# DLRM tower: regroup the small tables by vocabulary size with 10 or 8 rows per block, load and sum them slot by slot, and reshape the id, block and row layouts to match

A Trainium2 kernel in raw Bass, reviewed for correctness before it was run.

## The reference

~~~python
import numpy as np
import jax
import jax.numpy as jnp
def _softmax(x, axis=-1):
    return jax.nn.softmax(x, axis=axis)
def _gelu(x):
    return jax.nn.gelu(x, approximate=True)
def _silu(x):
    return jax.nn.silu(x)
def _sigmoid(x):
    return jax.nn.sigmoid(x)
def _layernorm(x, axis=-1, eps=1e-05):
    m = jnp.mean(x, axis=axis, keepdims=True)
    v = jnp.var(x, axis=axis, keepdims=True)
    return (x - m) / jnp.sqrt(v + eps)
def _scatter_add(tgt, idx, src, axis=0):
    return tgt.at[idx].add(src)
def _segment_sum(src, seg, n):
    return jax.ops.segment_sum(src, seg, n)
kernel_name = 'mk_dlrm_tower_d1_rec_r8_a3cba7'
def setup_inputs(seed: int=0):
    np.random.seed(seed)
    _w = jnp.asarray
    def _rec_inputs():
        import jax
        import jax.numpy as jnp
        _tk = jax.random.key(seed)
        dense_ctx = jax.random.normal(jax.random.fold_in(_tk, 190), (2048, 16), jnp.float32)
        ids = jnp.stack([jax.random.randint(jax.random.fold_in(_tk, 200 + f), (2048,), 0, v, jnp.int32) for f, v in enumerate([1000, 12500, 125000, 1250, 12500, 1250, 1250, 1000, 1000, 1250, 12500, 1250, 125000, 1000, 125000, 1000, 1250, 1250, 1000, 1000, 1000, 1250, 1250, 12500, 1000, 1250, 1000, 1000, 12500, 12500, 1000, 1250])], axis=1)
        tbl_0 = 0.05 * jax.random.normal(jax.random.fold_in(_tk, 500 + 0), (1000, 64), jnp.float32)
        tbl_1 = 0.05 * jax.random.normal(jax.random.fold_in(_tk, 500 + 1), (12500, 64), jnp.float32)
        tbl_2 = 0.05 * jax.random.normal(jax.random.fold_in(_tk, 500 + 2), (125000, 64), jnp.float32)
        tbl_3 = 0.05 * jax.random.normal(jax.random.fold_in(_tk, 500 + 3), (1250, 64), jnp.float32)
        tbl_4 = 0.05 * jax.random.normal(jax.random.fold_in(_tk, 500 + 4), (12500, 64), jnp.float32)
        tbl_5 = 0.05 * jax.random.normal(jax.random.fold_in(_tk, 500 + 5), (1250, 64), jnp.float32)
        tbl_6 = 0.05 * jax.random.normal(jax.random.fold_in(_tk, 500 + 6), (1250, 64), jnp.float32)
        tbl_7 = 0.05 * jax.random.normal(jax.random.fold_in(_tk, 500 + 7), (1000, 64), jnp.float32)
        tbl_8 = 0.05 * jax.random.normal(jax.random.fold_in(_tk, 500 + 8), (1000, 64), jnp.float32)
        tbl_9 = 0.05 * jax.random.normal(jax.random.fold_in(_tk, 500 + 9), (1250, 64), jnp.float32)
        tbl_10 = 0.05 * jax.random.normal(jax.random.fold_in(_tk, 500 + 10), (12500, 64), jnp.float32)
        tbl_11 = 0.05 * jax.random.normal(jax.random.fold_in(_tk, 500 + 11), (1250, 64), jnp.float32)
        tbl_12 = 0.05 * jax.random.normal(jax.random.fold_in(_tk, 500 + 12), (125000, 64), jnp.float32)
        tbl_13 = 0.05 * jax.random.normal(jax.random.fold_in(_tk, 500 + 13), (1000, 64), jnp.float32)
        tbl_14 = 0.05 * jax.random.normal(jax.random.fold_in(_tk, 500 + 14), (125000, 64), jnp.float32)
        tbl_15 = 0.05 * jax.random.normal(jax.random.fold_in(_tk, 500 + 15), (1000, 64), jnp.float32)
        tbl_16 = 0.05 * jax.random.normal(jax.random.fold_in(_tk, 500 + 16), (1250, 64), jnp.float32)
        tbl_17 = 0.05 * jax.random.normal(jax.random.fold_in(_tk, 500 + 17), (1250, 64), jnp.float32)
        tbl_18 = 0.05 * jax.random.normal(jax.random.fold_in(_tk, 500 + 18), (1000, 64), jnp.float32)
        tbl_19 = 0.05 * jax.random.normal(jax.random.fold_in(_tk, 500 + 19), (1000, 64), jnp.float32)
        tbl_20 = 0.05 * jax.random.normal(jax.random.fold_in(_tk, 500 + 20), (1000, 64), jnp.float32)
        tbl_21 = 0.05 * jax.random.normal(jax.random.fold_in(_tk, 500 + 21), (1250, 64), jnp.float32)
        tbl_22 = 0.05 * jax.random.normal(jax.random.fold_in(_tk, 500 + 22), (1250, 64), jnp.float32)
        tbl_23 = 0.05 * jax.random.normal(jax.random.fold_in(_tk, 500 + 23), (12500, 64), jnp.float32)
        tbl_24 = 0.05 * jax.random.normal(jax.random.fold_in(_tk, 500 + 24), (1000, 64), jnp.float32)
        tbl_25 = 0.05 * jax.random.normal(jax.random.fold_in(_tk, 500 + 25), (1250, 64), jnp.float32)
        tbl_26 = 0.05 * jax.random.normal(jax.random.fold_in(_tk, 500 + 26), (1000, 64), jnp.float32)
        tbl_27 = 0.05 * jax.random.normal(jax.random.fold_in(_tk, 500 + 27), (1000, 64), jnp.float32)
        tbl_28 = 0.05 * jax.random.normal(jax.random.fold_in(_tk, 500 + 28), (12500, 64), jnp.float32)
        tbl_29 = 0.05 * jax.random.normal(jax.random.fold_in(_tk, 500 + 29), (12500, 64), jnp.float32)
        tbl_30 = 0.05 * jax.random.normal(jax.random.fold_in(_tk, 500 + 30), (1000, 64), jnp.float32)
        tbl_31 = 0.05 * jax.random.normal(jax.random.fold_in(_tk, 500 + 31), (1250, 64), jnp.float32)
        _rk = jax.random.fold_in(_tk, 7)
        W_top1 = 0.0441942 * jax.random.normal(jax.random.fold_in(_tk, 801), (512, 512), jnp.float32)
        W_top2 = 0.0441942 * jax.random.normal(jax.random.fold_in(_tk, 802), (512, 256), jnp.float32)
        W_top3 = 0.0625 * jax.random.normal(jax.random.fold_in(_tk, 803), (256, 1), jnp.float32)
        b_top1 = jnp.zeros((512,), jnp.float32)
        b_top2 = jnp.zeros((256,), jnp.float32)
        return (dense_ctx, ids, tbl_0, tbl_1, tbl_2, tbl_3, tbl_4, tbl_5, tbl_6, tbl_7, tbl_8, tbl_9, tbl_10, tbl_11, tbl_12, tbl_13, tbl_14, tbl_15, tbl_16, tbl_17, tbl_18, tbl_19, tbl_20, tbl_21, tbl_22, tbl_23, tbl_24, tbl_25, tbl_26, tbl_27, tbl_28, tbl_29, tbl_30, tbl_31, W_top1, b_top1, W_top2, b_top2, W_top3)
    dense_ctx, ids, tbl_0, tbl_1, tbl_2, tbl_3, tbl_4, tbl_5, tbl_6, tbl_7, tbl_8, tbl_9, tbl_10, tbl_11, tbl_12, tbl_13, tbl_14, tbl_15, tbl_16, tbl_17, tbl_18, tbl_19, tbl_20, tbl_21, tbl_22, tbl_23, tbl_24, tbl_25, tbl_26, tbl_27, tbl_28, tbl_29, tbl_30, tbl_31, W_top1, b_top1, W_top2, b_top2, W_top3 = _rec_inputs()
    def _L0_rec_setup():
        import jax, jax.numpy as jnp
        import numpy as np
        NUM_FIELDS = 32
        BATCH = 2048
        EMBED_DIM = 64
        _pairs = np.array([(i, j) for i in range(NUM_FIELDS - 1) for j in range(i + 1, NUM_FIELDS)], dtype=np.int32)
        ROW = jnp.asarray(_pairs[:, 0])
        COL = jnp.asarray(_pairs[:, 1])
        key = jax.random.key(seed)
        x = jax.random.normal(key, (BATCH, NUM_FIELDS, EMBED_DIM), dtype=jnp.float32)
        return {'x': x}
    _L0_rec_all = _L0_rec_setup()
    _L0_rec_in = {k: v for k, v in _L0_rec_all.items() if k in ()}
    del _L0_rec_all
    return {'dense_ctx': dense_ctx, 'ids': ids, 'tbl_0': tbl_0, 'tbl_1': tbl_1, 'tbl_2': tbl_2, 'tbl_3': tbl_3, 'tbl_4': tbl_4, 'tbl_5': tbl_5, 'tbl_6': tbl_6, 'tbl_7': tbl_7, 'tbl_8': tbl_8, 'tbl_9': tbl_9, 'tbl_10': tbl_10, 'tbl_11': tbl_11, 'tbl_12': tbl_12, 'tbl_13': tbl_13, 'tbl_14': tbl_14, 'tbl_15': tbl_15, 'tbl_16': tbl_16, 'tbl_17': tbl_17, 'tbl_18': tbl_18, 'tbl_19': tbl_19, 'tbl_20': tbl_20, 'tbl_21': tbl_21, 'tbl_22': tbl_22, 'tbl_23': tbl_23, 'tbl_24': tbl_24, 'tbl_25': tbl_25, 'tbl_26': tbl_26, 'tbl_27': tbl_27, 'tbl_28': tbl_28, 'tbl_29': tbl_29, 'tbl_30': tbl_30, 'tbl_31': tbl_31, 'W_top1': W_top1, 'b_top1': b_top1, 'W_top2': W_top2, 'b_top2': b_top2, 'W_top3': W_top3}
def reference(dense_ctx, ids, tbl_0, tbl_1, tbl_2, tbl_3, tbl_4, tbl_5, tbl_6, tbl_7, tbl_8, tbl_9, tbl_10, tbl_11, tbl_12, tbl_13, tbl_14, tbl_15, tbl_16, tbl_17, tbl_18, tbl_19, tbl_20, tbl_21, tbl_22, tbl_23, tbl_24, tbl_25, tbl_26, tbl_27, tbl_28, tbl_29, tbl_30, tbl_31, W_top1, b_top1, W_top2, b_top2, W_top3):
    import jax
    import jax.numpy as jnp
    def _L0_rec_ref(x):
        import jax, jax.numpy as jnp
        import numpy as np
        NUM_FIELDS = 32
        BATCH = 2048
        EMBED_DIM = 64
        _pairs = np.array([(i, j) for i in range(NUM_FIELDS - 1) for j in range(i + 1, NUM_FIELDS)], dtype=np.int32)
        ROW = jnp.asarray(_pairs[:, 0])
        COL = jnp.asarray(_pairs[:, 1])
        s = jnp.sum(x, axis=-1)
        return s[:, ROW] * s[:, COL]
    e = jnp.stack([tbl_0[ids[:, 0]], tbl_1[ids[:, 1]], tbl_2[ids[:, 2]], tbl_3[ids[:, 3]], tbl_4[ids[:, 4]], tbl_5[ids[:, 5]], tbl_6[ids[:, 6]], tbl_7[ids[:, 7]], tbl_8[ids[:, 8]], tbl_9[ids[:, 9]], tbl_10[ids[:, 10]], tbl_11[ids[:, 11]], tbl_12[ids[:, 12]], tbl_13[ids[:, 13]], tbl_14[ids[:, 14]], tbl_15[ids[:, 15]], tbl_16[ids[:, 16]], tbl_17[ids[:, 17]], tbl_18[ids[:, 18]], tbl_19[ids[:, 19]], tbl_20[ids[:, 20]], tbl_21[ids[:, 21]], tbl_22[ids[:, 22]], tbl_23[ids[:, 23]], tbl_24[ids[:, 24]], tbl_25[ids[:, 25]], tbl_26[ids[:, 26]], tbl_27[ids[:, 27]], tbl_28[ids[:, 28]], tbl_29[ids[:, 29]], tbl_30[ids[:, 30]], tbl_31[ids[:, 31]]], axis=1)
    z = _L0_rec_ref(e)
    z = z.reshape(z.shape[0], -1)
    h = jnp.concatenate([z, dense_ctx], axis=1)
    h = jnp.maximum(h @ W_top1 + b_top1, 0.0)
    h = jnp.maximum(h @ W_top2 + b_top2, 0.0)
    y = h @ W_top3
    return y
_drawn_inputs = setup_inputs
def setup_inputs(seed=0):
    import zlib
    import numpy as np
    out = dict(_drawn_inputs(seed))
    spreads = {'b_top1': (0.0, 0.1), 'b_top2': (0.0, 0.1)}
    factors = {}
    for name, (base, spread) in spreads.items():
        noise = np.random.default_rng([zlib.crc32(name.encode()), seed]).standard_normal(out[name].shape)
        drawn = base * np.exp(spread * noise) if base else spread * noise
        out[name] = jnp.asarray(drawn.astype(out[name].dtype))
    for name, factor in factors.items():
        out[name] = (out[name] * factor).astype(out[name].dtype)
    return out
~~~

## The kernel before

This version passed the check below.

~~~python
from contextlib import ExitStack
import concourse.bass as bass
import numpy as np
from concourse import mybir
P = 128
BATCH, FIELDS, DIM = 2048, 32, 64
VOCAB = [1000, 12500, 125000, 1250, 12500, 1250, 1250, 1000, 1000, 1250, 12500, 1250, 125000, 1000, 125000, 1000,
         1250, 1250, 1000, 1000, 1000, 1250, 1250, 12500, 1000, 1250, 1000, 1000, 12500, 12500, 1000, 1250]
GATHERED = [f for v in (125000, 12500) for f in range(FIELDS) if VOCAB[f] == v]
SMALL = [f for v in (1250, 1000) for f in range(FIELDS) if VOCAB[f] == v]
NG, NS = len(GATHERED), len(SMALL)
DENSE = 16
PAIRS = [(i, j) for i in range(FIELDS - 1) for j in range(i + 1, FIELDS)]
H1, H2 = 512, 256
CHUNKS = BATCH // P
TILE_CHUNKS = 2
TB = TILE_CHUNKS * P
TILES = BATCH // TB
TURNS = TILES // 2
ROWS_PER_PARTITION = 10
R = ROWS_PER_PARTITION
PARTS = 3
STRIPS = 4
STRIP = P // STRIPS
PACKS = (NS + STRIPS - 1) // STRIPS
SLOTS = STRIPS * PACKS
PAIRS_OF_PACKS = PACKS // 2
PLACE = {f: n for n, f in enumerate(GATHERED + SMALL)}
SUMROWS = PARTS * FIELDS
KT = H1 // P
NT2 = H2 // P
PAIR_ROWS_LAST = len(PAIRS) - (KT - 1) * P
GATHERS = NG * TILE_CHUNKS
GROUPS = 3
PER_GROUP = GATHERS // GROUPS
BROADCASTS = STRIPS + STRIPS
ROUND = 12582912.0
BF16_ONE = np.uint16(0x3F80)
def constants():
    gather_rows = np.zeros((P, PACKS, SUMROWS))
    for s in range(NS):
        g, q = divmod(s, PACKS)
        for part in range(PARTS):
            for r in range(R):
                gather_rows[g * STRIP + part * R + r, q, part * FIELDS + NG + s] = 1
    pair = np.zeros((P, KT, 2, P))
    for n, ij in enumerate(PAIRS):
        for side in range(2):
            for part in range(PARTS):
                pair[part * FIELDS + PLACE[ij[side]], n // P, side, n % P] = 1
    ones = np.concatenate([gather_rows.reshape(P, -1), pair.reshape(P, -1), np.eye(P)], axis=1)
    counters = np.zeros((P, 2), np.float32)
    counters[:, 0] = np.arange(P)
    x = np.arange(P) % STRIP
    counters[:, 1] = np.where(x < PARTS * R, x % R, -1)
    return ones.astype(np.uint16) * BF16_ONE, counters
def dlrm_tower(nc, ids_rows, ids_slots, dense_t, small_tables, tables, W1, b1, W2, b2, W3, ones, counters, out):
    fp32, bf16, i32 = mybir.dt.float32, mybir.dt.bfloat16, mybir.dt.int32
    ALU, ACT, AX = mybir.AluOpType, mybir.ActivationFunctionType, mybir.AxisListType
    ctx = ExitStack()
    with ctx:
        def sb(name, shape, dt):
            return ctx.enter_context(nc.sbuf_tensor(name, shape, dt))
        def pb(name):
            return ctx.enter_context(nc.psum_tensor(name, [P, 512], fp32))
        def sem(name):
            return ctx.enter_context(nc.semaphore(name))
        ones_sb = sb("ones_sb", list(ones.shape), bf16)
        sel_rows = ones_sb[:, 0:PACKS * SUMROWS].rearrange("p (q m) -> p q m", q=PACKS)
        sel_pair = ones_sb[0:SUMROWS, PACKS * SUMROWS:PACKS * SUMROWS + KT * 2 * P].rearrange(
            "p (k s m) -> p k s m", k=KT, s=2)
        ident = ones_sb[:, PACKS * SUMROWS + KT * 2 * P:]
        count_sb = sb("count_sb", [P, 2], fp32)
        block_of_p, row_of_p = count_sb[:, 0:1], count_sb[:, 1:2]
        W1_sb = sb("W1_sb", [P, KT, H1], fp32)
        W2_sb = sb("W2_sb", [P, KT, H2], fp32)
        W3_sb = sb("W3_sb", [P, NT2], fp32)
        b1_sb = sb("b1_sb", [P, KT], fp32)
        b2_sb = sb("b2_sb", [P, NT2], fp32)
        rows = sb("rows", [P, PACKS, STRIPS * R * DIM], fp32)
        sums = sb("sums", [P, SLOTS, R], fp32)
        rest = sb("rest", [P, 2, SLOTS, R], fp32)
        sum_parts = sb("sum_parts", [P, SLOTS, STRIP], bf16)
        number = sb("number", [P, SLOTS * BATCH // P], i32)
        scaled = sb("scaled", [P, SLOTS * BATCH // P], fp32)
        block = sb("block", [P, SLOTS * BATCH // P], fp32)
        block_bf = sb("block_bf", [P, SLOTS * BATCH // P], bf16)
        row_bf = sb("row_bf", [P, SLOTS * BATCH // P], bf16)
        blocks_dram = nc.dram_tensor("blocks_dram", [TILES, SLOTS * TB], bf16).ap()
        row_dram = nc.dram_tensor("row_dram", [TILES, SLOTS * TB], bf16).ap()
        block_all = sb("block_all", [P, 2, SLOTS * TB], bf16)
        row_all = sb("row_all", [P, 2, PACKS, TB], bf16)
        onehot = sb("onehot", [P, 2, SLOTS, TB], bf16)
        picked = sb("picked", [P, 2, PACKS, TB], bf16)
        index = sb("index", [P, 2, TILE_CHUNKS, FIELDS], i32)
        gathered = sb("gathered", [P, 2, GATHERS, DIM], fp32)
        gsum = sb("gsum", [P, 2, NG, TILE_CHUNKS], fp32)
        grest = sb("grest", [P, 2, 2, NG, TILE_CHUNKS], fp32)
        gparts = sb("gparts", [P, 2, TILE_CHUNKS, PARTS, FIELDS], bf16)
        sums_t = sb("sums_t", [SUMROWS, 2, TB], bf16)
        right = sb("right", [P, 2, 2, TB], fp32)
        z = sb("z", [P, 2, KT, TB], fp32)
        h1 = sb("h1", [P, KT, TB], fp32)
        h2 = sb("h2", [P, NT2, TB], fp32)
        y_all = sb("y_all", [P, CHUNKS], fp32)
        ps_look = [pb("ps_look0"), pb("ps_look1")]
        ps_s = pb("ps_s")
        ps_left, ps_right = pb("ps_left"), pb("ps_right")
        ps_h1 = [pb("ps_h1a"), pb("ps_h1b")]
        ps_h2 = pb("ps_h2")
        ps_sum = ps_s[0:SUMROWS, 0:TB]
        ps_second = [ps_h2[:, 0:TB], ps_h1[0][:, 0:TB]]
        ps_y = ps_h1[1][:, 0:TILE_CHUNKS]
        ids_in = sem("ids_in")
        const_in = sem("const_in")
        count_in = sem("count_in")
        weights_in = sem("weights_in")
        bias_in = sem("bias_in")
        table_in = [sem(f"table_in{q}") for q in range(PACKS)]
        blocks_found = sem("blocks_found")
        blocks_stored = sem("blocks_stored")
        broadcast_in = [sem(f"broadcast_in{b}") for b in range(2)]
        index_in = [sem(f"index_in{b}") for b in range(2)]
        dense_in = [sem(f"dense_in{b}") for b in range(2)]
        gather_in = [[sem(f"gather_in{b}{g}") for g in range(GROUPS)] for b in range(2)]
        dve_step = sem("dve_step")
        tables_split = sem("tables_split")
        onehot_built = sem("onehot_built")
        looked_up = sem("looked_up")
        row_picked = sem("row_picked")
        gather_summed = sem("gather_summed")
        gather_split = sem("gather_split")
        sums_in_psum = sem("sums_in_psum")
        sums_copied = sem("sums_copied")
        pairs_in_psum = sem("pairs_in_psum")
        right_copied = sem("right_copied")
        z_ready = sem("z_ready")
        h1_in_psum = sem("h1_in_psum")
        h1_ready = sem("h1_ready")
        h2_in_psum = sem("h2_in_psum")
        h2_ready = sem("h2_ready")
        y_in_psum = sem("y_in_psum")
        y_free = sem("y_free")
        out_written = sem("out_written")
        def load_pack(eng, q):
            w = R * DIM
            for g in range(STRIPS):
                eng.dma_start(rows[:, q, g * w:(g + 1) * w], small_tables[q, :, g * w:(g + 1) * w]
                              ).then_inc(table_in[q], 16)
        bl = ctx.enter_context(nc.Block())
        @bl.sync
        def _(sp):
            def load_tile(t, b):
                w = PACKS * TB
                for g in range(STRIPS):
                    sp.dma_start(block_all[:, b, g * w:(g + 1) * w],
                                 blocks_dram[bass.ds(t, 1), g * w:(g + 1) * w].broadcast_to([P, w])
                                 ).then_inc(broadcast_in[b], 16)
            def load_rows(t, b):
                for g in range(STRIPS):
                    sp.dma_start(row_all[g * STRIP:(g + 1) * STRIP, b, :, :].rearrange("p q n -> p (q n)"),
                                 row_dram[bass.ds(t, 1), g * PACKS * TB:(g + 1) * PACKS * TB]
                                 .broadcast_to([STRIP, PACKS * TB])).then_inc(broadcast_in[b], 16)
            def load_index(t, b):
                sp.dma_start(index[:, b, :, :], ids_rows[:, bass.ds(t * TILE_CHUNKS, TILE_CHUNKS), :]
                             ).then_inc(index_in[b], 16)
            def load_dense(t, b):
                sp.dma_start(z[PAIR_ROWS_LAST:P, b, KT - 1, :], dense_t[:, bass.ds(t * TB, TB)]
                             ).then_inc(dense_in[b], 16)
            sp.dma_start(number[:, :], ids_slots).then_inc(ids_in, 16)
            load_index(0, 0)
            sp.dma_start(count_sb[:, :], counters).then_inc(count_in, 16)
            load_pack(sp, 0)
            sp.wait_ge(blocks_found, 2)
            sp.dma_start(blocks_dram.rearrange("t n -> (t n)").rearrange("(p x) -> p x", p=P), block_bf[:, :]
                         ).then_inc(blocks_stored, 16)
            sp.dma_start(row_dram.rearrange("t n -> (t n)").rearrange("(p x) -> p x", p=P), row_bf[:, :]
                         ).then_inc(blocks_stored, 16)
            load_pack(sp, 1)
            sp.wait_ge(blocks_stored, 32)
            load_tile(0, 0)
            load_rows(0, 0)
            for q in range(2, PACKS):
                load_pack(sp, q)
            load_index(1, 1)
            load_dense(0, 0)
            for k in range(KT):
                sp.dma_start(W1_sb[:, k, :], W1[k * P:(k + 1) * P, :]).then_inc(weights_in, 16)
            load_tile(1, 1)
            load_rows(1, 1)
            load_dense(1, 1)
            sp.dma_start(W2_sb[:, :, :], W2.rearrange("(k p) n -> p k n", p=P)).then_inc(weights_in, 16)
            with sp.Fori(0, TURNS - 1) as turn:
                for b in range(2):
                    t = turn * 2 + b
                    sp.wait_ge(onehot_built, t + 1)
                    load_tile(t + 2, b)
                    sp.wait_ge(row_picked, t * PAIRS_OF_PACKS + PAIRS_OF_PACKS)
                    load_rows(t + 2, b)
                    sp.wait_ge(gather_summed, t * GROUPS + GROUPS)
                    load_index(t + 2, b)
                    sp.wait_ge(h1_in_psum, t * 2 + 2)
                    load_dense(t + 2, b)
            sp.wait_ge(y_free, TILES + 1)
            sp.dma_start(out, y_all[:, :]).then_inc(out_written, 16)
            sp.wait_ge(out_written, 16)
        @bl.gpsimd
        def _(pool):
            for t in range(TILES):
                b = t % 2
                pool.wait_ge(index_in[b], 16 * (t // 2 + 1))
                for n in range(GATHERS):
                    f, c = divmod(n, TILE_CHUNKS)
                    if t >= 2 and n % PER_GROUP == 0:
                        pool.wait_ge(gather_summed, (t - 2) * GROUPS + n // PER_GROUP + 1)
                    pool.indirect_dma_start(
                        gathered[:, b, n, :], None, tables[GATHERED[f]],
                        bass.IndirectOffsetOnAxis(index[:, b, c, GATHERED[f]:GATHERED[f] + 1], 0)
                    ).then_inc(gather_in[b][n // PER_GROUP], 16)
        @bl.scalar
        def _(act):
            act.wait_ge(table_in[0], 16 * STRIPS)
            act.dma_start(ones_sb[:, :], ones.bitcast(bf16)).then_inc(const_in, 16)
            act.dma_start(b1_sb[:, :], b1).then_inc(bias_in, 16)
            act.dma_start(b2_sb[:, :], b2).then_inc(bias_in, 16)
            act.dma_start(W3_sb[:, :], W3).then_inc(weights_in, 16)
            act.wait_ge(bias_in, 32)
            act.nop().then_inc(y_free, 1)
            def copy_sums(t, b):
                act.wait_ge(sums_in_psum, t + 1)
                act.activation(sums_t[:, b, :], ps_sum, ACT.Copy).then_inc(sums_copied, 1)
            def copy_right(t, half):
                act.wait_ge(pairs_in_psum, t * 2 + half + 1)
                act.activation(right[:, half, :, :].rearrange("p k n -> p (k n)"), ps_right[:, :], ACT.Copy
                               ).then_inc(right_copied, 1)
            def second_units(t, k):
                act.wait_ge(h2_in_psum, t * NT2 + k + 1)
                act.activation(h2[:, k, :], ps_second[k], ACT.Relu, bias=b2_sb[:, k:k + 1]).then_inc(h2_ready, 1)
            def tile(t, b, more):
                for k in range(KT):
                    if k % 2 == 0:
                        act.wait_ge(h1_in_psum, t * 2 + k // 2 + 1)
                    act.activation(h1[:, k, :], ps_h1[k // 2][:, k % 2 * TB:(k % 2 + 1) * TB], ACT.Relu,
                                   bias=b1_sb[:, k:k + 1]).then_inc(h1_ready, 1)
                if more:
                    copy_sums(t + 1, 1 - b)
                for k in range(NT2):
                    second_units(t, k)
                    if more:
                        copy_right(t + 1, k)
                act.wait_ge(y_in_psum, t + 1)
                act.activation(y_all[:, bass.ds(t * TILE_CHUNKS, TILE_CHUNKS)], ps_y, ACT.Copy
                               ).then_inc(y_free, 1)
            copy_sums(0, 0)
            for half in range(2):
                copy_right(0, half)
            with act.Fori(0, TURNS - 1) as turn:
                for b in range(2):
                    tile(turn * 2 + b, b, True)
            for b in range(2):
                tile(TILES - 2 + b, b, b == 0)
        @bl.vector
        def _(dve):
            steps = [0]
            SPLIT_STEPS = 4
            def step(instruction, base=0):
                steps[0] += 1
                instruction.then_inc(dve_step, 1)
                dve.wait_ge(dve_step, base + steps[0])
            def split(parts, value, left, base=0):
                step(dve.tensor_copy(parts[0], value), base)
                step(dve.tensor_tensor(left[0], value, parts[0], ALU.subtract), base)
                step(dve.tensor_copy(parts[1], left[0]), base)
                step(dve.tensor_tensor(left[1], left[0], parts[1], ALU.subtract), base)
                return dve.tensor_copy(parts[2], left[1])
            def build_onehot(t, b, arrivals):
                dve.wait_ge(broadcast_in[b], arrivals)
                dve.tensor_scalar(onehot[:, b, :, :].rearrange("p s n -> p (s n)"), block_all[:, b, :],
                                  block_of_p, None, ALU.is_equal).then_inc(onehot_built, 1)
            def pick_rows(t, b):
                for i in range(PAIRS_OF_PACKS):
                    dve.wait_ge(looked_up, t * PAIRS_OF_PACKS + i + 1)
                    dve.scalar_tensor_tensor(
                        picked[:, b, 2 * i:2 * i + 2, :].rearrange("p q n -> p (q n)"),
                        row_all[:, b, 2 * i:2 * i + 2, :].rearrange("p q n -> p (q n)"),
                        row_of_p, ps_look[i % 2][:, :], ALU.is_equal, ALU.mult).then_inc(row_picked, 1)
            def sum_gathered(t, b, base):
                for g in range(GROUPS):
                    dve.wait_ge(gather_in[b][g], (t + 2 - b) * 8 * PER_GROUP)
                    n = slice(g * PER_GROUP, (g + 1) * PER_GROUP)
                    dve.tensor_reduce(gsum[:, b, :, :].rearrange("p f c -> p (f c)")[:, n],
                                      gathered[:, b, n, :], AX.X, ALU.add).then_inc(gather_summed, 1)
                dve.wait_ge(gather_summed, t * GROUPS + GROUPS)
                split([gparts[:, b, :, k, 0:NG].rearrange("p c f -> p f c") for k in range(PARTS)],
                      gsum[:, b, :, :], [grest[:, b, k, :, :] for k in range(2)], base).then_inc(gather_split, 1)
            def multiply_pairs(t, b):
                dve.wait_ge(right_copied, t * 2 + 1)
                dve.tensor_tensor(z[:, b, 0:2, :].rearrange("p k n -> p (k n)"), ps_left[:, :],
                                  right[:, 0, :, :].rearrange("p k n -> p (k n)"), ALU.mult).then_inc(z_ready, 1)
                dve.wait_ge(right_copied, t * 2 + 2)
                dve.tensor_tensor(z[:, b, 2, :], ps_left[:, 0:TB], right[:, 1, 0, :], ALU.mult
                                  ).then_inc(z_ready, 1)
                dve.tensor_tensor(z[0:PAIR_ROWS_LAST, b, 3, :], ps_left[0:PAIR_ROWS_LAST, TB:2 * TB],
                                  right[0:PAIR_ROWS_LAST, 1, 1, :], ALU.mult).then_inc(z_ready, 1)
            dve.wait_ge(ids_in, 16)
            step(dve.tensor_scalar(scaled[:, :], number[:, :], 1.0 / R, -0.45, ALU.mult, ALU.add))
            step(dve.tensor_scalar(block[:, :], scaled[:, :], ROUND, -ROUND, ALU.add, ALU.add))
            dve.tensor_copy(block_bf[:, :], block[:, :]).then_inc(blocks_found, 1)
            dve.scalar_tensor_tensor(row_bf[:, :], block[:, :], -float(R), number[:, :], ALU.mult, ALU.add
                                     ).then_inc(blocks_found, 1)
            dve.memset(sum_parts[:, :, :], 0.0).then_inc(dve_step, 1)
            dve.memset(gparts[:, :, :, :, :], 0.0).then_inc(dve_step, 1)
            steps[0] += 2
            dve.wait_ge(dve_step, steps[0])
            dve.wait_ge(count_in, 16)
            for i in range(PAIRS_OF_PACKS):
                for q in (2 * i, 2 * i + 1):
                    dve.wait_ge(table_in[q], 16 * STRIPS)
                    dve.tensor_reduce(sums[:, :, :].rearrange("p (g q) r -> p g q r", g=STRIPS)[:, :, q, :],
                                      rows[:, q, :].rearrange("p (g r d) -> p g r d", g=STRIPS, d=DIM),
                                      AX.X, ALU.add).then_inc(dve_step, 1)
                    steps[0] += 1
                dve.wait_ge(dve_step, steps[0])
                def of_pair(x):
                    return x.rearrange("p (g q) r -> p g q r", g=STRIPS)[:, :, 2 * i:2 * i + 2, :]
                split([of_pair(sum_parts[:, :, k * R:(k + 1) * R]) for k in range(PARTS)],
                      of_pair(sums[:, :, :]), [of_pair(rest[:, k, :, :]) for k in range(2)]).then_inc(tables_split, 1)
                if i == 0:
                    build_onehot(0, 0, 16 * BROADCASTS)
                if i == 1:
                    sum_gathered(0, 0, 0)
            pick_rows(0, 0)
            multiply_pairs(0, 0)
            build_onehot(1, 1, 16 * BROADCASTS)
            pick_rows(1, 1)
            sum_gathered(1, 1, 0)
            before = steps[0]
            with dve.Fori(0, TURNS - 1) as turn:
                for b in range(2):
                    t = turn * 2 + b
                    steps[0] = before
                    build_onehot(t + 2, b, (turn + 2) * 16 * BROADCASTS)
                    multiply_pairs(t + 1, 1 - b)
                    pick_rows(t + 2, b)
                    sum_gathered(t + 2, b, t * SPLIT_STEPS)
            multiply_pairs(TILES - 1, 1)
        @bl.tensor
        def _(pe):
            def look_up(t, b, i):
                for q in (2 * i, 2 * i + 1):
                    for g in range(STRIPS):
                        s = g * PACKS + q
                        last = pe.matmul(ps_look[i % 2][g * STRIP:(g + 1) * STRIP, q % 2 * TB:(q % 2 + 1) * TB],
                                         sum_parts[:, s, :], onehot[:, b, s, :], start=True, stop=True,
                                         tile_position=(0, g * STRIP))
                last.then_inc(looked_up, 1)
            def look_up_tile(t, b):
                pe.wait_ge(onehot_built, t + 1)
                for i in range(PAIRS_OF_PACKS):
                    if i == PAIRS_OF_PACKS - 1:
                        pe.wait_ge(row_picked, t * PAIRS_OF_PACKS + 1)
                    look_up(t, b, i)
            def transposed_sums(t, b):
                pe.wait_ge(row_picked, t * PAIRS_OF_PACKS + PAIRS_OF_PACKS)
                for q in range(PACKS):
                    pe.matmul(ps_sum, sel_rows[:, q, :], picked[:, b, q, :], start=(q == 0), stop=False)
                pe.wait_ge(gather_split, t + 1)
                for c in range(TILE_CHUNKS):
                    last = pe.matmul(ps_sum[:, c * P:(c + 1) * P],
                                     gparts[:, b, c, :, :].rearrange("p k f -> p (k f)"), ident,
                                     start=False, stop=(c == TILE_CHUNKS - 1))
                last.then_inc(sums_in_psum, 1)
            def pair_factors(t, b, half):
                if half == 0:
                    pe.wait_ge(sums_copied, t + 1)
                else:
                    pe.wait_ge(z_ready, t * 3 + 1)
                for k in range(2):
                    for side, ps in enumerate((ps_left, ps_right)):
                        last = pe.matmul(ps[:, k * TB:(k + 1) * TB], sel_pair[:, 2 * half + k, side, :],
                                         sums_t[:, b, :], start=True, stop=True)
                last.then_inc(pairs_in_psum, 1)
            def tile(t, b, prepare, look):
                pe.wait_ge(dense_in[b], (t + 2 - b) * 8)
                pe.wait_ge(z_ready, t * 3 + 3)
                for n in range(KT):
                    if n == 2:
                        pe.wait_ge(y_free, t + 1)
                    for k in range(KT):
                        last = pe.matmul(ps_h1[n // 2][:, n % 2 * TB:(n % 2 + 1) * TB],
                                         W1_sb[:, k, n * P:(n + 1) * P], z[:, b, k, :],
                                         start=(k == 0), stop=(k == KT - 1))
                    if n % 2:
                        last.then_inc(h1_in_psum, 1)
                if prepare:
                    transposed_sums(t + 1, 1 - b)
                for n in range(NT2):
                    for k in range(KT):
                        if n == 0:
                            pe.wait_ge(h1_ready, t * KT + k + 1)
                        last = pe.matmul(ps_second[n], W2_sb[:, k, n * P:(n + 1) * P], h1[:, k, :],
                                         start=(k == 0), stop=(k == KT - 1))
                    last.then_inc(h2_in_psum, 1)
                    if prepare:
                        pair_factors(t + 1, 1 - b, n)
                if look:
                    look_up_tile(t + 2, b)
                pe.wait_ge(h2_ready, t * NT2 + NT2)
                for c in range(TILE_CHUNKS):
                    for k in range(NT2):
                        last = pe.matmul(ps_y[:, c:c + 1], h2[:, k, c * P:(c + 1) * P], W3_sb[:, k:k + 1],
                                         start=(k == 0), stop=(k == NT2 - 1))
                last.then_inc(y_in_psum, 1)
            pe.wait_ge(const_in, 16)
            pe.wait_ge(onehot_built, 1)
            for i in range(PAIRS_OF_PACKS):
                pe.wait_ge(tables_split, i + 1)
                if i == PAIRS_OF_PACKS - 1:
                    pe.wait_ge(row_picked, 1)
                look_up(0, 0, i)
            transposed_sums(0, 0)
            for half in range(2):
                pair_factors(0, 0, half)
            look_up_tile(1, 1)
            pe.wait_ge(weights_in, 16 * (KT + 2))
            with pe.Fori(0, TURNS - 1) as turn:
                for b in range(2):
                    tile(turn * 2 + b, b, True, True)
            for b in range(2):
                tile(TILES - 2 + b, b, b == 0, False)
def kernel(**inputs):
    import concourse.bacc as _bacc
    from concourse.bass_utils import run_bass_kernel_spmd as _run
    nc = _bacc.Bacc("TRN2", target_bir_lowering=False, num_devices=1)
    a = {k: np.ascontiguousarray(v) for k, v in inputs.items()}
    ids = a["ids"].reshape(P, CHUNKS, FIELDS)
    by_slot = ids[:, :, SMALL + [SMALL[-1]] * (SLOTS - NS)].reshape(P, TILES, TILE_CHUNKS, SLOTS)
    ones, counters = constants()
    packed = np.zeros((PACKS, P, STRIPS, R * DIM), np.float32)
    for s, f in enumerate(SMALL):
        packed[s % PACKS, :VOCAB[f] // R, s // PACKS] = a[f"tbl_{f}"].reshape(-1, R * DIM)
    packed = packed.reshape(PACKS, P, STRIPS * R * DIM)
    arrays = {
        "ids_rows": ids,
        "small_tables": packed,
        "ids_slots": by_slot.transpose(1, 3, 2, 0).reshape(P, SLOTS * BATCH // P),
        "dense_t": a["dense_ctx"].reshape(P, CHUNKS, DENSE).transpose(2, 1, 0).reshape(DENSE, BATCH),
        "W1": a["W_top1"], "b1": a["b_top1"].reshape(KT, P).T,
        "W2": a["W_top2"], "b2": a["b_top2"].reshape(NT2, P).T,
        "W3": a["W_top3"].reshape(NT2, P).T, "ones": ones, "counters": counters,
    }
    for f in GATHERED:
        arrays[f"tbl_{f}"] = a[f"tbl_{f}"]
    arrays = {k: np.ascontiguousarray(v) for k, v in arrays.items()}
    ap = {k: nc.dram_tensor(f"in_{k}", v.shape, mybir.dt.from_np(v.dtype), kind="ExternalInput").ap()
          for k, v in arrays.items()}
    out = nc.dram_tensor("out_y", (P, CHUNKS), mybir.dt.float32, kind="ExternalOutput").ap()
    dlrm_tower(nc, ap["ids_rows"], ap["ids_slots"], ap["dense_t"], ap["small_tables"],
               {f: ap[f"tbl_{f}"] for f in GATHERED},
               ap["W1"], ap["b1"], ap["W2"], ap["b2"], ap["W3"], ap["ones"], ap["counters"], out)
    r = _run(nc, [{f"in_{k}": v for k, v in arrays.items()}], core_ids=[0])
    return r.results[0]["out_y"].reshape(BATCH, 1)
~~~

## The change

The small tables of 1250 and 1000 rows are now both cut into exactly 125 blocks, of 10 and 8 rows, so that fewer padded rows are loaded for the smaller ones. Slots are ordered so that two strips hold the 1250-row tables and two hold the 1000-row tables. The id arrays put each half on its own 64 partitions, so one instruction divides by 10 or 8 through a per-partition scalar. Each table has its own arrival semaphore, so its row sums can start as soon as it lands. The second index load moves earlier, and the first gathered sum moves behind the table loop.

~~~diff
--- before.py
+++ after.py
@@ -7,25 +7,31 @@
 VOCAB = [1000, 12500, 125000, 1250, 12500, 1250, 1250, 1000, 1000, 1250, 12500, 1250, 125000, 1000, 125000, 1000,
          1250, 1250, 1000, 1000, 1000, 1250, 1250, 12500, 1000, 1250, 1000, 1000, 12500, 12500, 1000, 1250]
 GATHERED = [f for v in (125000, 12500) for f in range(FIELDS) if VOCAB[f] == v]
 SMALL = [f for v in (1250, 1000) for f in range(FIELDS) if VOCAB[f] == v]
-NG, NS = len(GATHERED), len(SMALL)
+NG = len(GATHERED)
 DENSE = 16
 PAIRS = [(i, j) for i in range(FIELDS - 1) for j in range(i + 1, FIELDS)]
 H1, H2 = 512, 256
 CHUNKS = BATCH // P
 TILE_CHUNKS = 2
 TB = TILE_CHUNKS * P
 TILES = BATCH // TB
 TURNS = TILES // 2
-ROWS_PER_PARTITION = 10
-R = ROWS_PER_PARTITION
+PACKS, STRIPS = 6, 4
+SLOTS = PACKS * STRIPS
+STRIP = P // STRIPS
+BLOCKS = 125
+ROWS = [10, 10, 8, 8]
+RMAX = max(ROWS)
 PARTS = 3
-STRIPS = 4
-STRIP = P // STRIPS
-PACKS = (NS + STRIPS - 1) // STRIPS
-SLOTS = STRIPS * PACKS
+TABLE = []
+for vocab in (1250, 1000):
+    own = [f for f in SMALL if VOCAB[f] == vocab]
+    TABLE += own + [None] * (SLOTS // 2 - len(own))
 PAIRS_OF_PACKS = PACKS // 2
+NUMBERS = SLOTS * BATCH // P
+HALF = SLOTS // 2 * TB
 PLACE = {f: n for n, f in enumerate(GATHERED + SMALL)}
 SUMROWS = PARTS * FIELDS
 KT = H1 // P
 NT2 = H2 // P
@@ -36,27 +42,30 @@
 BROADCASTS = STRIPS + STRIPS
 ROUND = 12582912.0
 BF16_ONE = np.uint16(0x3F80)
 def constants():
-    gather_rows = np.zeros((P, PACKS, SUMROWS))
-    for s in range(NS):
-        g, q = divmod(s, PACKS)
+    sum_rows = np.zeros((P, PACKS, SUMROWS))
+    row_in_block = np.full(P, -1.0)
+    for g in range(STRIPS):
         for part in range(PARTS):
-            for r in range(R):
-                gather_rows[g * STRIP + part * R + r, q, part * FIELDS + NG + s] = 1
+            for r in range(ROWS[g]):
+                p = g * STRIP + part * RMAX + r
+                row_in_block[p] = r
+                for q in range(PACKS):
+                    if TABLE[g * PACKS + q] is not None:
+                        sum_rows[p, q, part * FIELDS + PLACE[TABLE[g * PACKS + q]]] = 1
     pair = np.zeros((P, KT, 2, P))
     for n, ij in enumerate(PAIRS):
         for side in range(2):
             for part in range(PARTS):
                 pair[part * FIELDS + PLACE[ij[side]], n // P, side, n % P] = 1
-    ones = np.concatenate([gather_rows.reshape(P, -1), pair.reshape(P, -1), np.eye(P)], axis=1)
-    counters = np.zeros((P, 2), np.float32)
-    counters[:, 0] = np.arange(P)
-    x = np.arange(P) % STRIP
-    counters[:, 1] = np.where(x < PARTS * R, x % R, -1)
+    ones = np.concatenate([sum_rows.reshape(P, -1), pair.reshape(P, -1), np.eye(P)], axis=1)
+    rows = np.repeat([ROWS[0], ROWS[-1]], P // 2)
+    counters = np.stack([np.arange(P), row_in_block, 1.0 / rows, -rows], axis=1).astype(np.float32)
     return ones.astype(np.uint16) * BF16_ONE, counters
 def dlrm_tower(nc, ids_rows, ids_slots, dense_t, small_tables, tables, W1, b1, W2, b2, W3, ones, counters, out):
     fp32, bf16, i32 = mybir.dt.float32, mybir.dt.bfloat16, mybir.dt.int32
+    small = bf16
     ALU, ACT, AX = mybir.AluOpType, mybir.ActivationFunctionType, mybir.AxisListType
     ctx = ExitStack()
     with ctx:
         def sb(name, shape, dt):
@@ -69,28 +78,28 @@
         sel_rows = ones_sb[:, 0:PACKS * SUMROWS].rearrange("p (q m) -> p q m", q=PACKS)
         sel_pair = ones_sb[0:SUMROWS, PACKS * SUMROWS:PACKS * SUMROWS + KT * 2 * P].rearrange(
             "p (k s m) -> p k s m", k=KT, s=2)
         ident = ones_sb[:, PACKS * SUMROWS + KT * 2 * P:]
-        count_sb = sb("count_sb", [P, 2], fp32)
-        block_of_p, row_of_p = count_sb[:, 0:1], count_sb[:, 1:2]
+        count_sb = sb("count_sb", [P, 4], fp32)
+        block_of_p, row_of_p, inverse_of_p, minus_rows_of_p = [count_sb[:, n:n + 1] for n in range(4)]
         W1_sb = sb("W1_sb", [P, KT, H1], fp32)
         W2_sb = sb("W2_sb", [P, KT, H2], fp32)
         W3_sb = sb("W3_sb", [P, NT2], fp32)
         b1_sb = sb("b1_sb", [P, KT], fp32)
         b2_sb = sb("b2_sb", [P, NT2], fp32)
-        rows = sb("rows", [P, PACKS, STRIPS * R * DIM], fp32)
-        sums = sb("sums", [P, SLOTS, R], fp32)
-        rest = sb("rest", [P, 2, SLOTS, R], fp32)
+        rows = sb("rows", [P, PACKS, sum(ROWS) * DIM], fp32)
+        sums = sb("sums", [P, SLOTS, RMAX], fp32)
+        rest = sb("rest", [P, 2, SLOTS, RMAX], fp32)
         sum_parts = sb("sum_parts", [P, SLOTS, STRIP], bf16)
-        number = sb("number", [P, SLOTS * BATCH // P], i32)
-        scaled = sb("scaled", [P, SLOTS * BATCH // P], fp32)
-        block = sb("block", [P, SLOTS * BATCH // P], fp32)
-        block_bf = sb("block_bf", [P, SLOTS * BATCH // P], bf16)
-        row_bf = sb("row_bf", [P, SLOTS * BATCH // P], bf16)
-        blocks_dram = nc.dram_tensor("blocks_dram", [TILES, SLOTS * TB], bf16).ap()
-        row_dram = nc.dram_tensor("row_dram", [TILES, SLOTS * TB], bf16).ap()
-        block_all = sb("block_all", [P, 2, SLOTS * TB], bf16)
-        row_all = sb("row_all", [P, 2, PACKS, TB], bf16)
+        number = sb("number", [P, NUMBERS], i32)
+        scaled = sb("scaled", [P, NUMBERS], fp32)
+        block = sb("block", [P, NUMBERS], fp32)
+        block_small = sb("block_small", [P, NUMBERS], small)
+        row_small = sb("row_small", [P, NUMBERS], small)
+        blocks_dram = nc.dram_tensor("blocks_dram", [2, TILES, HALF], small).ap()
+        row_dram = nc.dram_tensor("row_dram", [2, TILES, HALF], small).ap()
+        block_all = sb("block_all", [P, 2, SLOTS * TB], small)
+        row_all = sb("row_all", [P, 2, PACKS, TB], small)
         onehot = sb("onehot", [P, 2, SLOTS, TB], bf16)
         picked = sb("picked", [P, 2, PACKS, TB], bf16)
         index = sb("index", [P, 2, TILE_CHUNKS, FIELDS], i32)
         gathered = sb("gathered", [P, 2, GATHERS, DIM], fp32)
@@ -115,9 +124,9 @@
         const_in = sem("const_in")
         count_in = sem("count_in")
         weights_in = sem("weights_in")
         bias_in = sem("bias_in")
-        table_in = [sem(f"table_in{q}") for q in range(PACKS)]
+        table_in = [sem(f"table_in{s}") for s in range(SLOTS)]
         blocks_found = sem("blocks_found")
         blocks_stored = sem("blocks_stored")
         broadcast_in = [sem(f"broadcast_in{b}") for b in range(2)]
         index_in = [sem(f"index_in{b}") for b in range(2)]
@@ -141,27 +150,30 @@
         h2_ready = sem("h2_ready")
         y_in_psum = sem("y_in_psum")
         y_free = sem("y_free")
         out_written = sem("out_written")
+        def slots_of(q):
+            return [s for s in range(q, SLOTS, PACKS) if TABLE[s] is not None]
+        def columns(s):
+            g = s // PACKS
+            return slice(sum(ROWS[:g]) * DIM, sum(ROWS[:g + 1]) * DIM)
         def load_pack(eng, q):
-            w = R * DIM
-            for g in range(STRIPS):
-                eng.dma_start(rows[:, q, g * w:(g + 1) * w], small_tables[q, :, g * w:(g + 1) * w]
-                              ).then_inc(table_in[q], 16)
+            for s in slots_of(q):
+                eng.dma_start(rows[:, q, columns(s)], small_tables[q, :, columns(s)]).then_inc(table_in[s], 16)
         bl = ctx.enter_context(nc.Block())
         @bl.sync
         def _(sp):
+            W = PACKS * TB
             def load_tile(t, b):
-                w = PACKS * TB
                 for g in range(STRIPS):
-                    sp.dma_start(block_all[:, b, g * w:(g + 1) * w],
-                                 blocks_dram[bass.ds(t, 1), g * w:(g + 1) * w].broadcast_to([P, w])
+                    sp.dma_start(block_all[:, b, g * W:(g + 1) * W],
+                                 blocks_dram[g // 2, bass.ds(t, 1), g % 2 * W:(g % 2 + 1) * W].broadcast_to([P, W])
                                  ).then_inc(broadcast_in[b], 16)
             def load_rows(t, b):
                 for g in range(STRIPS):
                     sp.dma_start(row_all[g * STRIP:(g + 1) * STRIP, b, :, :].rearrange("p q n -> p (q n)"),
-                                 row_dram[bass.ds(t, 1), g * PACKS * TB:(g + 1) * PACKS * TB]
-                                 .broadcast_to([STRIP, PACKS * TB])).then_inc(broadcast_in[b], 16)
+                                 row_dram[g // 2, bass.ds(t, 1), g % 2 * W:(g % 2 + 1) * W].broadcast_to([STRIP, W])
+                                 ).then_inc(broadcast_in[b], 16)
             def load_index(t, b):
                 sp.dma_start(index[:, b, :, :], ids_rows[:, bass.ds(t * TILE_CHUNKS, TILE_CHUNKS), :]
                              ).then_inc(index_in[b], 16)
             def load_dense(t, b):
@@ -169,21 +181,21 @@
                              ).then_inc(dense_in[b], 16)
             sp.dma_start(number[:, :], ids_slots).then_inc(ids_in, 16)
             load_index(0, 0)
             sp.dma_start(count_sb[:, :], counters).then_inc(count_in, 16)
+            load_index(1, 1)
             load_pack(sp, 0)
             sp.wait_ge(blocks_found, 2)
-            sp.dma_start(blocks_dram.rearrange("t n -> (t n)").rearrange("(p x) -> p x", p=P), block_bf[:, :]
+            sp.dma_start(blocks_dram.rearrange("h t n -> (h t n)").rearrange("(p x) -> p x", p=P), block_small[:, :]
                          ).then_inc(blocks_stored, 16)
-            sp.dma_start(row_dram.rearrange("t n -> (t n)").rearrange("(p x) -> p x", p=P), row_bf[:, :]
+            sp.dma_start(row_dram.rearrange("h t n -> (h t n)").rearrange("(p x) -> p x", p=P), row_small[:, :]
                          ).then_inc(blocks_stored, 16)
             load_pack(sp, 1)
             sp.wait_ge(blocks_stored, 32)
             load_tile(0, 0)
             load_rows(0, 0)
             for q in range(2, PACKS):
                 load_pack(sp, q)
-            load_index(1, 1)
             load_dense(0, 0)
             for k in range(KT):
                 sp.dma_start(W1_sb[:, k, :], W1[k * P:(k + 1) * P, :]).then_inc(weights_in, 16)
             load_tile(1, 1)
@@ -218,9 +230,9 @@
                         bass.IndirectOffsetOnAxis(index[:, b, c, GATHERED[f]:GATHERED[f] + 1], 0)
                     ).then_inc(gather_in[b][n // PER_GROUP], 16)
         @bl.scalar
         def _(act):
-            act.wait_ge(table_in[0], 16 * STRIPS)
+            act.wait_ge(table_in[0], 16)
             act.dma_start(ones_sb[:, :], ones.bitcast(bf16)).then_inc(const_in, 16)
             act.dma_start(b1_sb[:, :], b1).then_inc(bias_in, 16)
             act.dma_start(b2_sb[:, :], b2).then_inc(bias_in, 16)
             act.dma_start(W3_sb[:, :], W3).then_inc(weights_in, 16)
@@ -302,34 +314,35 @@
                                   ).then_inc(z_ready, 1)
                 dve.tensor_tensor(z[0:PAIR_ROWS_LAST, b, 3, :], ps_left[0:PAIR_ROWS_LAST, TB:2 * TB],
                                   right[0:PAIR_ROWS_LAST, 1, 1, :], ALU.mult).then_inc(z_ready, 1)
             dve.wait_ge(ids_in, 16)
-            step(dve.tensor_scalar(scaled[:, :], number[:, :], 1.0 / R, -0.45, ALU.mult, ALU.add))
+            dve.wait_ge(count_in, 16)
+            step(dve.tensor_scalar(scaled[:, :], number[:, :], inverse_of_p, -0.45, ALU.mult, ALU.add))
             step(dve.tensor_scalar(block[:, :], scaled[:, :], ROUND, -ROUND, ALU.add, ALU.add))
-            dve.tensor_copy(block_bf[:, :], block[:, :]).then_inc(blocks_found, 1)
-            dve.scalar_tensor_tensor(row_bf[:, :], block[:, :], -float(R), number[:, :], ALU.mult, ALU.add
+            dve.tensor_copy(block_small[:, :], block[:, :]).then_inc(blocks_found, 1)
+            dve.scalar_tensor_tensor(row_small[:, :], block[:, :], minus_rows_of_p, number[:, :], ALU.mult, ALU.add
                                      ).then_inc(blocks_found, 1)
             dve.memset(sum_parts[:, :, :], 0.0).then_inc(dve_step, 1)
             dve.memset(gparts[:, :, :, :, :], 0.0).then_inc(dve_step, 1)
-            steps[0] += 2
+            dve.memset(sums[:, :, :], 0.0).then_inc(dve_step, 1)
+            steps[0] += 3
             dve.wait_ge(dve_step, steps[0])
-            dve.wait_ge(count_in, 16)
             for i in range(PAIRS_OF_PACKS):
                 for q in (2 * i, 2 * i + 1):
-                    dve.wait_ge(table_in[q], 16 * STRIPS)
-                    dve.tensor_reduce(sums[:, :, :].rearrange("p (g q) r -> p g q r", g=STRIPS)[:, :, q, :],
-                                      rows[:, q, :].rearrange("p (g r d) -> p g r d", g=STRIPS, d=DIM),
-                                      AX.X, ALU.add).then_inc(dve_step, 1)
-                    steps[0] += 1
+                    for s in slots_of(q):
+                        dve.wait_ge(table_in[s], 16)
+                        dve.tensor_reduce(sums[:, s, 0:ROWS[s // PACKS]],
+                                          rows[:, q, columns(s)].rearrange("p (r d) -> p r d", d=DIM),
+                                          AX.X, ALU.add).then_inc(dve_step, 1)
+                        steps[0] += 1
                 dve.wait_ge(dve_step, steps[0])
                 def of_pair(x):
                     return x.rearrange("p (g q) r -> p g q r", g=STRIPS)[:, :, 2 * i:2 * i + 2, :]
-                split([of_pair(sum_parts[:, :, k * R:(k + 1) * R]) for k in range(PARTS)],
+                split([of_pair(sum_parts[:, :, k * RMAX:(k + 1) * RMAX]) for k in range(PARTS)],
                       of_pair(sums[:, :, :]), [of_pair(rest[:, k, :, :]) for k in range(2)]).then_inc(tables_split, 1)
                 if i == 0:
                     build_onehot(0, 0, 16 * BROADCASTS)
-                if i == 1:
-                    sum_gathered(0, 0, 0)
+            sum_gathered(0, 0, 0)
             pick_rows(0, 0)
             multiply_pairs(0, 0)
             build_onehot(1, 1, 16 * BROADCASTS)
             pick_rows(1, 1)
@@ -433,18 +446,20 @@
     from concourse.bass_utils import run_bass_kernel_spmd as _run
     nc = _bacc.Bacc("TRN2", target_bir_lowering=False, num_devices=1)
     a = {k: np.ascontiguousarray(v) for k, v in inputs.items()}
     ids = a["ids"].reshape(P, CHUNKS, FIELDS)
-    by_slot = ids[:, :, SMALL + [SMALL[-1]] * (SLOTS - NS)].reshape(P, TILES, TILE_CHUNKS, SLOTS)
+    by_slot = ids[:, :, [SMALL[0] if f is None else f for f in TABLE]]
+    by_slot = by_slot.reshape(P, TILES, TILE_CHUNKS, 2, SLOTS // 2).transpose(3, 1, 4, 2, 0)
     ones, counters = constants()
-    packed = np.zeros((PACKS, P, STRIPS, R * DIM), np.float32)
-    for s, f in enumerate(SMALL):
-        packed[s % PACKS, :VOCAB[f] // R, s // PACKS] = a[f"tbl_{f}"].reshape(-1, R * DIM)
-    packed = packed.reshape(PACKS, P, STRIPS * R * DIM)
+    packed = np.zeros((PACKS, P, sum(ROWS) * DIM), np.float32)
+    for s, f in enumerate(TABLE):
+        g, q = divmod(s, PACKS)
+        if f is not None:
+            packed[q, :BLOCKS, sum(ROWS[:g]) * DIM:sum(ROWS[:g + 1]) * DIM] = a[f"tbl_{f}"].reshape(BLOCKS, -1)
     arrays = {
         "ids_rows": ids,
         "small_tables": packed,
-        "ids_slots": by_slot.transpose(1, 3, 2, 0).reshape(P, SLOTS * BATCH // P),
+        "ids_slots": by_slot.reshape(P, NUMBERS),
         "dense_t": a["dense_ctx"].reshape(P, CHUNKS, DENSE).transpose(2, 1, 0).reshape(DENSE, BATCH),
         "W1": a["W_top1"], "b1": a["b_top1"].reshape(KT, P).T,
         "W2": a["W_top2"], "b2": a["b_top2"].reshape(NT2, P).T,
         "W3": a["W_top3"].reshape(NT2, P).T, "ones": ones, "counters": counters,
~~~

## The check

The check is the build for the chip, then a run in the instruction-level simulator with its race detector on. The run must end, and the outputs must be finite and agree with the reference within bounds. The ways it can end:

A. it passes
B. a data race: two accesses to the same memory (SBUF, PSUM or DRAM) that nothing orders, a PSUM bank conflict among them
C. a semaphore race: a wait that different increments can meet, or an increment or clear that is not ordered with a wait and can change what the wait sees
D. deadlock or hang: instructions wait on each other for ever, whether the build finds the cycle, the simulator stops, or the run times out
E. NaN or inf turns up in an output or on the way
F. wrong values: finite, but they differ from the reference by more than the check allows
G. a read of memory that was never written or still holds another tile's data, or an access out of bounds
H. the build refuses the kernel: no space, an operand or instruction that the hardware rules do not allow, or a check of the builder such as low-precision accumulation
I. the chip stops the program with an error

## The review, before the run

**Slots and constants.** `SMALL` has 11 tables of 1250 rows and 12 of 1000. `TABLE` therefore has 24 entries with a single `None`, at slot 11 (g=1, q=5). Slots 0–11 are strips 0 and 1 (`ROWS` 10) and slots 12–23 are strips 2 and 3 (`ROWS` 8). 1250/10 and 1000/8 are both 125, so `reshape(BLOCKS, -1)` gives 640 or 512 columns. `columns(s)` yields 0:640, 640:1280, 1280:1792 and 1792:2304, matching `sum(ROWS) * DIM` = 2304. No use of the removed `R` or `NS` remains.

**Id layout, the place that deserves the least trust.** After the transpose, `by_slot` is (2, 8, 12, 2, 128), 49152 values, or 384 per partition. The first half is 24576 = 64 × 384, so partitions 0–63 hold only 1250-row ids and 64–127 only 1000-row ids. That matches `np.repeat([ROWS[0], ROWS[-1]], P // 2)`. The DRAM shape `[2, TILES, HALF]` with `HALF` = 3072 flattens in the same order. `blocks_dram[g // 2, bass.ds(t, 1), g % 2 * W:(g % 2 + 1) * W]` with `W` = 1536 picks exactly slots 6g to 6g+5. An integer index beside `bass.ds` is new here, but `small_tables[q, :, ...]` already relied on the dropped dimension.

**Numerics.** For 10 rows the scaled value lies in b−0.45..b+0.45; for 8 rows it lies in b−0.45..b+0.425. Both round to b. Blocks (≤124) and rows (≤9) are exact in bf16. `inverse_of_p` with the immediate −0.45 mixes a pointer and a constant in one `tensor_scalar`. The Trainium skill, in "DVE: scalar operands, raw-bit mode, write accounting and state across instructions", describes an immediate as fp32 whatever the other scalar's dtype, so the mix is expected.

**Unwritten memory.** Slot 11's columns in `rows` are never loaded, and `slots_of` also keeps the reduction from reading them. The split still reads `sums` for slot 11, and rows 8–9 of strips 2 and 3. `dve.memset(sums[:, :, :], 0.0)` covers both, and `steps[0] += 3` plus the wait orders it before the first reduction. Columns 30–31 of `sum_parts` keep their memset. `packed` zeroes partitions 125–127. Slot 11 gets valid ids from `SMALL[0]`, a 1250-row table in the right half, and its `sum_rows` entries are zero.

**Selection.** The constants use p = g·32 + part·10 + r, and the split writes columns `k * RMAX` onward. Those agree. Unused positions have row −1 and never match.

**Semaphores.**
- Each loaded slot's `table_in[s]` gets one increment of 16 and is waited at 16; ScalarE waits on slot 0 only.
- `table_in[11]` gets none and nobody waits on it.
- The total rises from 44 to 62, below the 256 on the core, of which some are reserved.
- `dve_step` counts 2 steps, 3 memsets, 23 reductions and the splits. `steps[0]` advances with each, and every wait asks for the full count so far.
- The loop restarts from `before` with base `t * SPLIT_STEPS`, four split steps per tile, unchanged.
- `count_in` is waited before the first use of `inverse_of_p`, and its DMA precedes `sp.wait_ge(blocks_found, 2)`, so there is no cycle.

**Moved work.** `load_index(1, 1)` writes the other index buffer under its own semaphore. `sum_gathered(0, 0, 0)` waits for 96 on each group, from 6 gathers × 16. GpSimd issues tiles 0 and 1 without waiting on `gather_summed`. TensorE's last early lookup waits for `row_picked` 1, which VectorE reaches after `tables_split` 3 and the gathered sum, neither of which needs that lookup.

**Buffers and PSUM.** `row_all` and `block_all` reuse still waits on `row_picked` and `onehot_built`, and 8 broadcasts × 16 matches `16 * BROADCASTS`. `blocks_dram` and `row_dram` are read only after `blocks_stored` reaches 32. Bank use is untouched. `rows` shrinks from 61440 to 55296 bytes per partition.

Chances: A 92%, B 1%, C 1%, D 1%, E 0.5%, F 2%, G 0.5%, H 1.5%, I 0.5%.

Forecast: A.

## The result

The version passed the check.

## Why

The pass is shown. No run of another version of this change is shown, so the failures described for small slips come from reading the code.

**Dividing by 10 or 8 per partition.** `1.0 / rows` and `-rows` are made from 10 on partitions 0–63 and from 8 on partitions 64–127. The transpose `(3, 1, 4, 2, 0)` puts the half of the slots first. Each half is 8 × 12 × 2 × 128 = 24576 ids, exactly 64 partitions of 384. No partition mixes the two sizes. With the half left inside the tile axis, as in the earlier layout, some 1000-row ids would be divided by 10 and some 1250-row ids by 8, and finite but wrong sums would come out.

**Rounding to a block.** For 10 rows the fraction before rounding runs from −0.45 to +0.45. For 8 rows it runs from −0.45 to +0.425. At least 0.05 remains to the halfway point, which at block numbers up to 124 is far more than the fp32 error in 0.1 can use. Block numbers up to 124 and row numbers up to 9 are whole numbers that bf16 holds exactly.

**Three places that must agree on layout.** The split writes `sum_parts[:, :, k * RMAX:(k + 1) * RMAX]`. The constants use `p = g * STRIP + part * RMAX + r`. `row_in_block` keeps −1 wherever r is not below `ROWS[g]`. A stride of `ROWS[g]` in the constants alone would have shifted the second and third bf16 parts of strips 2 and 3.

**Entries of `sums` that no reduction writes.** Slot 11 has no table, and slots 12–23 fill only 8 of 10 entries, yet the split reads all of them. `dve.memset(sums[:, :, :], 0.0)` fills them. `steps[0] += 3` and the wait after it order the memset before the first reduction. Without the memset the split would read memory never written. The −1 mask would not help, because `pick_rows` applies it only after the split has read that memory.

**Earlier need for the counters.** VectorE now waits for `count_in` before it computes blocks. On the SP queue, the counter load stands before `sp.wait_ge(blocks_found, 2)`, so the data arrives without help from VectorE. Had the load stood after that wait, SP would have waited for VectorE and VectorE for SP.

**One semaphore per table.** Each loaded slot gets one DMA and one increment of 16, and VectorE waits for 16. `slots_of` drives both the loads and the reductions, so slot 11 has neither. A loop over every slot on the VectorE side alone would have waited for ever on `table_in[11]`.

**Moved gathered sum.** It waits for 2 × 8 × 6 = 96 per group, which the six gathers of each group supply. GpSimd waits on `gather_summed` only from tile 2 on. TensorE's third lookup needs `tables_split` at 3 and one `row_picked`. VectorE reaches both from the table loads, the first broadcasts, the first lookup and the gathers, none of which needs the third lookup. The loop's `dve_step` base still advances by four for each tile.

The evidence does not settle how close the output came to the bounds, or whether the new order is faster.

## On a chip

The simulator pass leaves open whether the chip rounds between the two additions of `ROUND` and `-ROUND` as the simulator does. "VectorE: DVE Perf Modes" in the Trainium skill gives fp32 arithmetic inside the engine, which supports the trick, but no chip run is shown. Nothing shown tells the effect on time of the 23 separate table loads and reductions.

## The review in hindsight

The forecast was right. The deciding step was the count for the id layout: "The first half is 24576 = 64 × 384, so partitions 0–63 hold only 1250-row ids". That closed one place where a wrong answer could have come out finite, with only the comparison to show it.

The check of unwritten memory was equally useful. It listed both holes in `sums`, the empty slot and the two spare entries of the 8-row slots, and tied them to the memset and to its wait.

One small gap remains in the numerics. The review says the scaled values "round to b" but does not state the margin, which is 0.05 for 10 rows, nor that 0.1 is inexact in fp32. The conclusion holds all the same.

## What to carry to other kernels

When a uniform size becomes two sizes chosen by a per-partition scalar, multiply out the host layout and confirm that every value in a partition belongs to the size that the partition's scalar was made from. Then list every element that a full-width read still covers but the shortened writes no longer reach, and find the line that initialises it and the wait that orders it. When an operand is needed earlier than before, confirm that its load stands before any wait in its own queue that depends on the new consumer.
